# A change to a kernel

A Trainium2 kernel in raw Bass. Each change is traced through the code before it is run; then its result is given, and at the end why.

## The inputs

From the reference program:

~~~python
kernel_name = 'mk_conv_preact_d1_conv_nhwc256_65b4f3'
_drawn_inputs = setup_inputs
def setup_inputs(seed: int = 0):
    np.random.seed(seed)
    _w = jnp.asarray
    def _rec_inputs():
        import jax
        import jax.numpy as jnp
        _gk = jax.random.key(seed)
        x = -0.000125 + 0.9999 * jax.random.normal(jax.random.fold_in(_gk, 1), (2, 256, 256, 256), jnp.float32)
        return x
    x = _rec_inputs()
    def _L0_conv_setup():
        import jax, jax.numpy as jnp
        import numpy as np
        import math
        K = 3
        PAD = 1
        S = 2
        HEADS = 8
        def _unfold(z, k, pad, s):
            B, C, H, W = z.shape
            zp = jnp.pad(z, ((0, 0), (0, 0), (pad, pad), (pad, pad)))
            oh = (H + 2 * pad - k) // s + 1
            ow = (W + 2 * pad - k) // s + 1
            ri = jnp.arange(oh)[:, None] * s + jnp.arange(k)[None, :]
            rj = jnp.arange(ow)[:, None] * s + jnp.arange(k)[None, :]
            p = zp[:, :, ri, :]
            p = p[:, :, :, :, rj]
            cols = jnp.transpose(p, (0, 1, 3, 5, 2, 4)).reshape(B, C * k * k, oh * ow)
            return cols
        def _fold(cols, out_size, k, pad, s):
            B, Ckk, L = cols.shape
            C = Ckk // (k * k)
            Ho, Wo = out_size
            oh = (Ho + 2 * pad - k) // s + 1
            ow = (Wo + 2 * pad - k) // s + 1
            patches = cols.reshape(B, C, k, k, oh, ow)
            zp = jnp.zeros((B, C, Ho + 2 * pad, Wo + 2 * pad), cols.dtype)
            for ki in range(k):
                for kj in range(k):
                    zp = zp.at[:, :, ki:ki + oh * s:s, kj:kj + ow * s:s].add(patches[:, :, ki, kj])
            return zp[:, :, pad:pad + Ho, pad:pad + Wo]
        key = jax.random.key(seed)
        k1, k2, k3, k4 = jax.random.split(key, 4)
        B, H, W, C = (2, 256, 256, 256)
        kk = K * K
        x = jax.random.normal(k1, (B, H, W, C), dtype=jnp.float32)
        attn_w = jax.random.normal(k2, (K ** 4 * HEADS, C), dtype=jnp.float32) * 0.02
        attn_b = jnp.zeros((K ** 4 * HEADS,), dtype=jnp.float32)
        fan_out = kk * C
        conv_w = jax.random.normal(k3, (kk * C, C), dtype=jnp.float32) * math.sqrt(2.0 / fan_out)
        proj_w = jax.random.normal(k4, (C, C), dtype=jnp.float32) * 0.02
        proj_b = jnp.zeros((C,), dtype=jnp.float32)
        return {'x': x, 'attn_w': attn_w, 'attn_b': attn_b, 'conv_w': conv_w, 'proj_w': proj_w, 'proj_b': proj_b}
    _L0_conv_all = _L0_conv_setup()
    _L0_conv_in = {k: v for k, v in _L0_conv_all.items() if k in ('attn_w', 'attn_b', 'conv_w', 'proj_w', 'proj_b', )}
    del _L0_conv_all
    return {
        "x": x,
        "L0_conv_attn_w": _L0_conv_in["attn_w"],
        "L0_conv_attn_b": _L0_conv_in["attn_b"],
        "L0_conv_conv_w": _L0_conv_in["conv_w"],
        "L0_conv_proj_w": _L0_conv_in["proj_w"],
        "L0_conv_proj_b": _L0_conv_in["proj_b"],
    }
def setup_inputs(seed=0):
    import zlib
    import numpy as np
    out = dict(_drawn_inputs(seed))
    spreads = {'L0_conv_attn_b': (0.0, 2.0), 'L0_conv_proj_b': (0.0, 0.1)}
    factors = {'L0_conv_attn_w': 28.246}
    for name, (base, spread) in spreads.items():
        noise = np.random.default_rng([zlib.crc32(name.encode()), seed]).standard_normal(out[name].shape)
        drawn = base * np.exp(spread * noise) if base else spread * noise
        out[name] = jnp.asarray(drawn.astype(out[name].dtype))
    for name, factor in factors.items():
        out[name] = (out[name] * factor).astype(out[name].dtype)
    return out
~~~

## The kernel

This version passes the check below.

~~~python
from contextlib import ExitStack
import concourse.bass as bass
from concourse import mybir
from concourse.alu_op_type import AluOpType as ALU
F32 = mybir.dt.float32
F32R = mybir.dt.float32r
ACT = mybir.ActivationFunctionType
B, H, W, C = 2, 256, 256, 256
P = 128
HEADS, HD, Q = 8, 32, 9
GROUPS, GC = 32, 8
J = 128
NT = B * J
AHEAD = 6
BODY = 6
PF = 3 * HEADS
NF = 3 * PF
NA = Q * NF
NG, GT, GR = 10, 13, 26
KP = Q * (GT + 1)
YR = NG * GR
BANKS = ((0, 3), (3, 6), (6, 8), (8, 10))
EV = (2, 3, 5, 7, 9)
VD = 16 * NG
AD = 16 * 3
SM = 12
ZPAD = 192
SLOT = ZPAD + 264
LROW = Q * SLOT + 48
SCR = 128 * 8500
WINDOWS = ((0, 5, 0, 9, ZPAD + 48), (5, 5, 8, 11, ZPAD), (10, 4, 18, 8, ZPAD))
ODD = P + 1
KJ_AT = (1, 2, 0)
W_DMAS = 6
ZEROED = 7
EPS = 1e-5
SCALE = HD ** -0.5
STAT_W = 32
STAT_TILES = 2 * W // STAT_W
STAT_STEPS = 9
STAT_DONE = STAT_STEPS * B
class At:
    def __init__(self, i, c):
        self.i, self.c = i, c
    def __add__(self, n):
        return At(self.i, self.c + n)
def lin(t, k, m=0):
    return k * t + m if isinstance(t, int) else (BODY * k) * t.i + (k * t.c + m)
def pairs(t, k, m=0):
    return k * (t // 2) + m if isinstance(t, int) else (BODY // 2 * k) * t.i + (k * (t.c // 2) + m)
def ring(t, n):
    return (t if isinstance(t, int) else t.c) % n
def image(t):
    return (t if isinstance(t, int) else t.c) // J
def present(t):
    return (not isinstance(t, int)) or 0 <= t < NT
def is_first(t):
    return isinstance(t, int) and t % J == 0
def is_last(t):
    return isinstance(t, int) and t % J == J - 1
def run(eng, step):
    for t in range(-AHEAD, 2):
        step(t)
    with eng.Fori(0, 20) as i:
        for c in range(BODY):
            step(At(i, 2 + c))
    for t in range(122, 130):
        step(t)
    with eng.Fori(0, 20) as i:
        for c in range(BODY):
            step(At(i, 130 + c))
    for t in range(250, NT + 1):
        step(t)
def build(nc, x, conv_wt, attn_wt, attn_b, proj_wt, proj_b, avg_m, ident_m, out):
    with ExitStack() as ctx:
        def sb(name, shape, dtype=F32):
            return ctx.enter_context(nc.sbuf_tensor(name, shape, dtype))
        def ps(name, shape):
            return ctx.enter_context(nc.psum_tensor(name, shape, F32))
        def sem(name):
            return ctx.enter_context(nc.semaphore(name))
        wvh = sb("wvh", [P, 2, 3, 3, C], F32R)
        wvl = sb("wvl", [P, 2, 3, 3, C], F32R)
        wa = sb("wa", [P, 2, NA])
        wp = sb("wp", [P, 2, C])
        ab = sb("ab", [P, NA])
        pb = sb("pb", [P, C])
        ident = sb("ident", [P, P])
        gmean = sb("gmean", [P, B, GROUPS])
        vscale = sb("vscale", [P, B, 3])
        vzero = sb("vzero", [P, 1])
        cstat = sb("cstat", [P, B, 2, 2])
        pscale = sb("pscale", [P, B, 2])
        pbias = sb("pbias", [P, B, 2])
        xraw = sb("xraw", [P, 2, 2, 2, C])
        xh = sb("xh", [P, 2, 4, 2 * P + 2], F32R)
        xl = sb("xl", [P, 2, 4, 2 * P + 2], F32R)
        vtok = sb("vtok", [P, 3, Q, C])
        agvg = sb("agvg", [P, 2 * NG * (C + GR * PF)])
        tl = sb("tl", [P, 2, NA])
        half = sb("half", [P, 4, NF])
        quart = sb("quart", [P, 2, NF])
        one = sb("one", [P, 3, NF])
        slab = sb("slab", [P, 2, 2, 2 * C])
        res = sb("res", [P, 2, 2, 2 * C])
        pooled = sb("pooled", [P, 2, 2, P])
        y3 = sb("y3", [P, 2, 2, 3, YR])
        vg = agvg[:, 0:2 * NG * C].rearrange("p (k g c) -> p k g c", k=2, g=NG)
        ag = agvg[:, 2 * NG * C:].rearrange("p (k g r f) -> p k g r f", k=2, g=NG, r=GR)
        xt = [agvg[:, k * STAT_W * C:(k + 1) * STAT_W * C].rearrange("p (w c) -> p w c", c=C) for k in range(2)]
        wvt = vtok[:].rearrange("p k q c -> p (k q c)")[:, 0:2 * Q * C].rearrange(
            "p (a i j c) -> p a i j c", a=2, i=3, j=3)
        avgm = half[:].rearrange("p q f -> p (q f)")[:, 0:P]
        slabf = slab[:].rearrange("p k e f -> p (k e f)")
        resf = res[:].rearrange("p k h f -> p (k h f)")
        bn = [f.rearrange("p (t k) -> p t k", k=6) for f in
              (slabf[:, n * STAT_TILES * 6:(n + 1) * STAT_TILES * 6] if n < 16 else
               resf[:, (n - 16) * STAT_TILES * 6:(n - 15) * STAT_TILES * 6] for n in range(GROUPS))]
        used = 16 * STAT_TILES * 6
        mv = slabf[:, used:used + 2 * GROUPS].rearrange("p (g k) -> p g k", k=2)
        dev, vpart, gstd, mpart = (resf[:, used + n * GROUPS:used + (n + 1) * GROUPS] for n in range(4))
        NS = B * (C + 1)
        tlf = tl[:].rearrange("p k f -> p (k f)")
        mean_c, rstd_c = (tlf[:, n * NS:(n + 1) * NS].rearrange("p (b c) -> p b c", b=B) for n in range(2))
        psv = ps("psv", [P, 2, 512])
        psc = ps("psc", [P, 2, 2, C])
        psl = ps("psl", [P, 2, 512])
        psp = ps("psp", [P, 2, C])
        psx = ps("psx", [P, 512])
        scr = nc.dram_tensor("scr_probs", (3, SCR), F32, kind="Internal").ap()
        sstat = nc.dram_tensor("scr_stat", (B, 2, C + 1), F32, kind="Internal").ap()
        s_w = sem("s_weights")
        s_w2 = sem("s_conv_weights")
        s_wh = sem("s_conv_weights_hi")
        s_wl = sem("s_conv_weights_lo")
        s_zero = sem("s_zeroed")
        s_scr = sem("s_scratch_zeroed")
        s_xt = [sem("s_xt0"), sem("s_xt1")]
        s_bn = sem("s_bn")
        s_bnag = sem("s_bn_aggregated")
        s_st = sem("s_stat_vector")
        s_stp = sem("s_stat_pe")
        s_sta = sem("s_stat_act")
        s_std = sem("s_stat_stored")
        s_stl = sem("s_stat_loaded")
        s_ps = sem("s_pooled_scales_set")
        s_xl = [sem("s_x_loaded0"), sem("s_x_loaded1")]
        s_xm = sem("s_x_less_mean")
        s_xh = sem("s_x_hi")
        s_lo = sem("s_x_lo")
        s_vmm = sem("s_v_products")
        s_vev = sem("s_v_evacuated")
        s_vg = [sem("s_vg0"), sem("s_vg1")]
        s_sl = [sem("s_slab_loaded0"), sem("s_slab_loaded1")]
        s_pa = sem("s_slab_summed")
        s_um = sem("s_slab_transposed")
        s_pu = sem("s_pooled_evacuated")
        s_l = sem("s_logits")
        s_sm = sem("s_softmax_steps")
        s_exp = sem("s_exp")
        s_as = sem("s_probs_stored")
        s_ag = [sem("s_ag0"), sem("s_ag1")]
        s_c = sem("s_combined")
        s_ye = sem("s_y_evacuated")
        s_pj = sem("s_projected")
        s_rl = [sem("s_res_loaded0"), sem("s_res_loaded1")]
        s_rb = sem("s_res_biased")
        s_ra = sem("s_res_added")
        s_rs = [sem("s_res_stored0"), sem("s_res_stored1")]
        def wait(eng, s, v):
            if isinstance(v, int) and v <= 0:
                return
            eng.wait_ge(s, v)
        x_rows = x.rearrange("b h w c -> (b h) w c")
        def columns(a, t):
            b = image(t)
            return a[b].rearrange("(h m) w c -> m h (w c)", m=P)[:, :, bass.ds(lin(t, 2 * C, -2 * C * J * b - C), 2 * C)]
        def column(a, b, w):
            return a[b].rearrange("(h m) w c -> m h (w c)", m=P)[:, :, w * C:(w + 1) * C]
        def res_dmas(t):
            return pairs(t, 16, 16 + (16 * image(t) if ring(t, 2) == 0 else 0))
        def move_v(eng, t, first, last):
            k, r = ring(t, 2), ring(t, 3)
            wait(eng, s_vev, lin(t, EV[-1], EV[-1]))
            for g in range(first, last):
                lo, hi = max(0, GT * g - 1), min(P, GT * g + GT)
                at = Q * (lo - (GT * g - 1))
                src = vtok[lo:hi, r].rearrange("p q c -> p (q c)")
                eng.dma_start(vg[at:at + Q * (hi - lo), k, g], src).then_inc(s_vg[k], 16)
        block = ctx.enter_context(nc.Block())
        @block.sync
        def _(sp):
            sp.dma_start(avgm, avg_m).then_inc(s_w, 16)
            sp.dma_start(wvt, conv_wt.rearrange("(a p) i j o -> p a i j o", p=P)).then_inc(s_w2, 16)
            def stat_tiles(i):
                for k in range(2):
                    if not (isinstance(i, int) and i == 0):
                        sp.wait_ge(s_bn, 2 * i - 1 + k)
                    n = i % (W // STAT_W)
                    src = x.rearrange("b (a h) w c -> (b a) h (w c)", a=2)[
                        bass.ds((i // (W // STAT_W)) * 2 + k, 1), :, bass.ds(n * STAT_W * C, STAT_W * C)]
                    sp.dma_start(xt[k], src.rearrange("o h f -> (o h) f").rearrange(
                        "h (w c) -> h w c", c=C)).then_inc(s_xt[k], 16)
            stat_tiles(0)
            sp.dma_start(wa[:], attn_wt.rearrange("(a p) f -> p a f", p=P)).then_inc(s_w, 16)
            sp.dma_start(wp[:], proj_wt.rearrange("(a p) o -> p a o", p=P)).then_inc(s_w, 16)
            sp.dma_start(ab[:], attn_b.partition_broadcast(P)).then_inc(s_w, 16)
            sp.dma_start(pb[:], proj_b.partition_broadcast(P)).then_inc(s_w, 16)
            sp.dma_start(ident[:], ident_m).then_inc(s_w, 16)
            with sp.Fori(1, B * STAT_TILES // 2) as i:
                stat_tiles(i)
            sp.wait_ge(s_st, STAT_DONE)
            sp.dma_start(sstat[:, 0:1], mean_c[0:1]).then_inc(s_std, 16)
            sp.dma_start(sstat[:, 1:2], rstd_c[0:1]).then_inc(s_std, 16)
            def load_x(t):
                k = ring(t, 2)
                wait(sp, s_lo, lin(t, 1, -1))
                for a in range(2):
                    src = x_rows[bass.ds(lin(t, 2), 2), a * P:(a + 1) * P, :].rearrange("h w c -> w h c")
                    sp.dma_start(xraw[:, k, a], src).then_inc(s_xl[k], 16)
            def store_probs(t):
                k = ring(t, 2)
                wait(sp, s_sm, lin(t, SM, SM))
                dst = bass.AP(scr.tensor, ring(t, 3) * SCR + LROW + ZPAD, [[LROW, P], [SLOT, Q], [1, NF]])
                sp.dma_start(dst, tl[:, k].rearrange("p (q f) -> p q f", q=Q)).then_inc(s_as, 16)
            def load_probs(t):
                k = ring(t, 2)
                wait(sp, s_as, lin(t, 16, 16))
                for l0, m, r0, nr, at in WINDOWS:
                    src = bass.AP(scr.tensor, ring(t, 3) * SCR + l0 * LROW + at, [[SLOT, Q * m], [GT * LROW, NG], [1, nr * PF]])
                    dst = ag[Q * l0:Q * (l0 + m), k, :, r0:r0 + nr].rearrange("p g r f -> p g (r f)")
                    sp.dma_start(dst, src).then_inc(s_ag[k], 16)
            load_x(0)
            load_x(1)
            sp.wait_ge(s_std, 32)
            with nc.allow_non_contiguous_dma(reason="a few statistics"):
                for b in range(B):
                    for k in range(2):
                        sp.dma_start(cstat[:, b, k, :],
                                     sstat[b, k, 1:C + 1].rearrange("(a c) -> c a", a=2)).then_inc(s_stl, 16)
                    src = bass.AP(sstat.tensor, (2 * b + 1) * (C + 1), [[2, P], [1, 3]])
                    sp.dma_start(vscale[:, b], src).then_inc(s_stl, 16)
            sp.wait_ge(s_zero, ZEROED)
            for k in range(3):
                sp.dma_start(scr[k].rearrange("(p f) -> p f", p=P),
                             agvg[:, 2 * NG * C:2 * NG * C + SCR // P]).then_inc(s_scr, 16)
            sp.wait_ge(s_scr, 48)
            def step(t):
                if present(t + 1):
                    move_v(sp, t + 1, 0, NG // 2)
                    load_probs(t + 1)
                if present(t + 2):
                    store_probs(t + 2)
                if present(t + 5) and not (isinstance(t, int) and t + 5 < 2):
                    load_x(t + 5)
            run(sp, step)
        @block.gpsimd
        def _(pool):
            nc.gpsimd.memset(tlf[:, 0:2 * NS], 0.0).then_inc(s_zero, 1)
            nc.gpsimd.memset(y3[:], 0.0).then_inc(s_zero, 1)
            nc.gpsimd.memset(vzero[:], 0.0).then_inc(s_zero, 1)
            nc.gpsimd.memset(xh[:, :, :, P:P + 1].bitcast(F32), 0.0).then_inc(s_zero, 1)
            nc.gpsimd.memset(xl[:, :, :, P:P + 1].bitcast(F32), 0.0).then_inc(s_zero, 1)
            pool.wait_ge(s_wh, 1)
            pool.wait_ge(s_wl, 1)
            nc.gpsimd.memset(vtok[:, 0, 0:Q:3], 0.0).then_inc(s_zero, 1)
            pool.wait_ge(s_st, STAT_DONE)
            pool.wait_ge(s_w, W_DMAS * 16)
            def less_mean(t):
                k = ring(t, 2)
                wait(pool, s_xl[k], pairs(t, 32, 32))
                cols = xraw[:, k].rearrange("p a r (g c) -> p (a r) g c", c=GC)
                mean = gmean[:, image(t)].unsqueeze(1).unsqueeze(3).broadcast_to([P, 4, GROUPS, GC])
                nc.gpsimd.tensor_tensor(cols, cols, mean, ALU.subtract).then_inc(s_xm, 1)
            def load_slab(t):
                k, b = ring(t, 2), image(t)
                wait(pool, s_um, lin(t, 1, -1))
                src = x[b].rearrange("(i e) w c -> i e (w c)", e=2)[:, :, bass.ds(lin(t, 2 * C, -2 * C * J * b), 2 * C)]
                pool.dma_start(slab[:, k], src).then_inc(s_sl[k], 16)
            def sum_slab(t):
                k = ring(t, 2)
                wait(pool, s_sl[k], pairs(t, 16, 16))
                nc.gpsimd.tensor_tensor(slab[:, k, 0], slab[:, k, 0], slab[:, k, 1], ALU.add).then_inc(s_pa, 1)
                wait(pool, s_pa, lin(t, 2, 1))
                nc.gpsimd.tensor_tensor(slab[:, k, 0, 0:C], slab[:, k, 0, 0:C], slab[:, k, 0, C:2 * C],
                                        ALU.add).then_inc(s_pa, 1)
            def load_res(t):
                k = ring(t, 2)
                if not (isinstance(t, int) and t < 2):
                    wait(pool, s_rs[k], res_dmas(t + -2))
                if is_first(t):
                    b = image(t)
                    if b > 0:
                        pool.dma_start(res[:, k, :, 0:C], column(x, b - 1, W - 1)).then_inc(s_rl[k], 16)
                    pool.dma_start(res[:, k, :, C:2 * C], column(x, b, 0)).then_inc(s_rl[k], 16)
                else:
                    pool.dma_start(res[:, k], columns(x, t)).then_inc(s_rl[k], 16)
            def bias_res(t):
                k = ring(t, 2)
                n = 1 if isinstance(t, int) and t == 0 else 2
                wait(pool, s_rl[k], res_dmas(t))
                tile = res[:, k, :, (2 - n) * C:].rearrange("p h (w c) -> p h w c", c=C)
                nc.gpsimd.tensor_tensor(tile, tile, pb[:].unsqueeze(1).unsqueeze(1).broadcast_to([P, 2, n, C]),
                                        ALU.add).then_inc(s_rb, 1)
            def store_res(t):
                k = ring(t, 2)
                if is_first(t):
                    b = image(t)
                    if b > 0:
                        pool.dma_start(column(out, b - 1, W - 1), res[:, k, :, 0:C]).then_inc(s_rs[k], 16)
                    pool.dma_start(column(out, b, 0), res[:, k, :, C:2 * C]).then_inc(s_rs[k], 16)
                else:
                    pool.dma_start(columns(out, t), res[:, k]).then_inc(s_rs[k], 16)
            def step(t):
                if present(t):
                    load_res(t)
                if present(t + 4):
                    less_mean(t + 4)
                if present(t + 5):
                    sum_slab(t + 5)
                if present(t + 6):
                    load_slab(t + 6)
                if present(t + -1):
                    wait(pool, s_ra, lin(t, 2))
                if present(t):
                    bias_res(t)
                if present(t + -1):
                    store_res(t + -1)
            run(pool, step)
            pool.wait_ge(s_rs[0], res_dmas(NT - 2))
            pool.dma_start(res[:, 0, :, 0:C], column(x, B - 1, W - 1)).then_inc(s_rl[0], 16)
            pool.wait_ge(s_rl[0], res_dmas(NT - 2) + 16)
            nc.gpsimd.tensor_tensor(res[:, 0, :, 0:C], res[:, 0, :, 0:C],
                                    pb[:].unsqueeze(1).broadcast_to([P, 2, C]), ALU.add).then_inc(s_rb, 1)
            pool.wait_ge(s_ra, 2 * NT + 1)
            pool.dma_start(column(out, B - 1, W - 1), res[:, 0, :, 0:C]).then_inc(s_rs[0], 16)
            pool.wait_ge(s_rs[1], res_dmas(NT - 1))
            pool.wait_ge(s_rs[0], res_dmas(NT - 2) + 16)
        @block.tensor
        def _(pe):
            pe.wait_ge(s_w, W_DMAS * 16)
            for b in range(B):
                pe.wait_ge(s_st, STAT_STEPS * b + 1)
                nc.tensor.matmul(psx[:, 0:GROUPS], avgm, mpart, start=True, stop=True).then_inc(s_stp, 1)
                pe.wait_ge(s_st, STAT_STEPS * b + 5)
                nc.tensor.matmul(psx[:, 0:GROUPS], avgm, vpart, start=True, stop=True).then_inc(s_stp, 1)
            def product(t, bank, at, row, ki, n):
                k = ring(t, 2)
                first = (ODD - 1, 0, ODD)[ki]
                kj = slice(0, 2) if n == 2 else slice(2, 3)
                terms = [(x_part, w_part, a) for a in range(2)
                         for x_part, w_part in ((xl, wvh), (xh, wvl), (xh, wvh))]
                for m, (x_part, w_part, a) in enumerate(terms):
                    last = nc.tensor.matmul(psv[:, bank, at * C:(at + n) * C],
                                            x_part[:, k, 2 * a + row, first:first + P],
                                            w_part[:, a, ki, kj].rearrange("p j c -> p (j c)"),
                                            start=(m == 0), stop=(m == len(terms) - 1))
                return last
            def v_group(t, i):
                bank = (ring(t, 2) + i) % 2
                if i == 0:
                    wait(pe, s_lo, lin(t, 1, 1))
                wait(pe, s_vev, lin(t, 9, EV[i - 2]) if i >= 2 else lin(t, 9, EV[3 + i] - 9))
                if i == 0:
                    product(t, bank, 0, 0, 0, 1)
                    last = product(t, bank, 1, 0, 1, 1)
                elif i == 1:
                    last = product(t, bank, 0, 0, 2, 1)
                else:
                    last = product(t, bank, 0, 1, i - 2, 2)
                last.then_inc(s_vmm, 1)
            def logits(t):
                k = ring(t, 2)
                wait(pe, s_pu, lin(t, 1, 1))
                wait(pe, s_sm, lin(t, SM, 1 - SM))
                for n in range(2):
                    for a in range(2):
                        last = nc.tensor.matmul(psl[:, n, 0:NA // 2], pooled[:, k, a],
                                                wa[:, a, n * (NA // 2):(n + 1) * (NA // 2)],
                                                start=(a == 0), stop=(a == 1))
                last.then_inc(s_l, 1)
            def combine(t, s):
                k = ring(t, 2)
                if s == 0:
                    wait(pe, s_vg[k], pairs(t, VD, VD))
                    wait(pe, s_ag[k], pairs(t, AD, AD))
                wait(pe, s_ye, lin(t, 4, s - 1))
                g0, g1 = BANKS[s]
                for g in range(g0, g1):
                    probs = ag[0:KP, k, g].rearrange("p r (n j) -> p n r j", n=HEADS)
                    for n in range(HEADS):
                        part = slice(HD * (n % 4), HD * (n % 4) + HD)
                        last = nc.tensor.matmul(psc[part, s % 2, n // 4, 3 * GR * (g - g0):3 * GR * (g - g0 + 1)],
                                                vg[0:KP, k, g, n * HD:(n + 1) * HD], probs[:, n],
                                                start=True, stop=True, skip_group_check=True)
                last.then_inc(s_c, 1)
            def project(t, h):
                k = ring(t, 2)
                wait(pe, s_ye, lin(t, 4, 4))
                wait(pe, s_ra, lin(t, 2, h))
                for n in range(2):
                    for a in range(2):
                        last = nc.tensor.matmul(psp[:, n], y3[:, k, a, n, 1 + h * P:1 + (h + 1) * P], wp[:, a],
                                                start=(a == 0), stop=(a == 1))
                last.then_inc(s_pj, 1)
            def transpose_slab(t):
                k = ring(t, 2)
                wait(pe, s_pa, lin(t, 2, 2))
                wait(pe, s_pu, lin(t, 1))
                for a in range(2):
                    last = nc.tensor.transpose(psx[:, a * P:(a + 1) * P], slab[:, k, 0, a * P:(a + 1) * P], ident[:])
                last.then_inc(s_um, 1)
            pe.wait_ge(s_st, STAT_DONE)
            pe.wait_ge(s_wl, 1)
            pe.wait_ge(s_zero, ZEROED)
            def step(t):
                here, ahead = present(t), present(t + 2)
                if here:
                    combine(t, 0)
                if ahead:
                    v_group(t + 2, 0)
                if present(t + 4):
                    transpose_slab(t + 4)
                if here:
                    combine(t, 1)
                if present(t + -1):
                    project(t + -1, 0)
                if ahead:
                    v_group(t + 2, 1)
                if here:
                    combine(t, 2)
                if present(t + 3):
                    logits(t + 3)
                if here:
                    combine(t, 3)
                if ahead:
                    v_group(t + 2, 2)
                if present(t + -1):
                    project(t + -1, 1)
                if ahead:
                    v_group(t + 2, 3)
                    v_group(t + 2, 4)
            run(pe, step)
            pe.wait_ge(s_ye, 4 * NT)
            pe.wait_ge(s_ra, 2 * NT)
            for h in range(2):
                for a in range(2):
                    last = nc.tensor.matmul(psp[:, h], y3[:, 1, a, 2, 1 + h * P:1 + (h + 1) * P], wp[:, a],
                                            start=(a == 0), stop=(a == 1))
            last.then_inc(s_pj, 1)
        def halves(a, k):
            lead = a[:, k]
            return bass.AP(lead.tensor, lead.offset, [list(lead.ap[0]), list(lead.ap[1]), [ODD, 2], [1, P]])
        def by_parity(k):
            return xraw[:, k].rearrange("p a r (l e) -> p (a r) e l", e=2)
        @block.scalar
        def _(act):
            act.wait_ge(s_w2, 16)
            nc.scalar.activation(wvh[:], wvt, ACT.Copy).then_inc(s_wh, 1)
            for b in range(B):
                act.wait_ge(s_st, STAT_STEPS * b + 6)
                nc.scalar.activation(gstd, gstd, ACT.Sqrt).then_inc(s_sta, 1)
            def x_hi(t):
                k = ring(t, 2)
                wait(act, s_xm, lin(t, 1, 1))
                wait(act, s_vmm, lin(t, 5, -5))
                nc.scalar.activation(halves(xh, k), by_parity(k), ACT.Copy).then_inc(s_xh, 1)
            def v_out(t, i):
                k, bank = ring(t, 3), (ring(t, 2) + i) % 2
                b = image(t)
                wait(act, s_vmm, lin(t, 5, i + 1))
                if i == 2:
                    wait(act, s_vg[ring(t, 2)], pairs(t, VD))
                if i < 2:
                    for n in range(2 - i):
                        ki = 2 * i + n
                        nc.scalar.activation(vtok[:, k, 3 * ki + 1], psv[:, bank, n * C:(n + 1) * C], ACT.Copy,
                                             scale=vscale[:, b, ki:ki + 1]).then_inc(s_vev, 1)
                else:
                    ki = i - 2
                    nc.scalar.activation(vtok[:, k, 3 * ki + 2], psv[:, bank, 0:C], ACT.Copy,
                                         scale=vscale[:, b, ki:ki + 1]).then_inc(s_vev, 1)
                    nc.scalar.activation(vtok[:, (k + 1) % 3, 3 * ki], psv[:, bank, C:2 * C], ACT.Copy,
                                         scale=vzero[:] if is_last(t) else vscale[:, b, ki:ki + 1]).then_inc(s_vev, 1)
            def exp(t):
                k = ring(t, 2)
                wait(act, s_sm, lin(t, SM, 6))
                nc.scalar.activation(tl[:, k], tl[:, k], ACT.Exp, scale=SCALE).then_inc(s_exp, 1)
            def pool_out(t):
                k, b = ring(t, 2), image(t)
                wait(act, s_um, lin(t, 1, 1))
                wait(act, s_l, lin(t, 1, -1))
                for a in range(2):
                    last = nc.scalar.activation(pooled[:, k, a], psx[:, a * P:(a + 1) * P], ACT.Identity,
                                                scale=pscale[:, b, a:a + 1], bias=pbias[:, b, a:a + 1])
                last.then_inc(s_pu, 1)
            act.wait_ge(s_ps, 3)
            act.wait_ge(s_zero, ZEROED)
            def step(t):
                ahead = present(t + 2)
                if present(t + 3):
                    x_hi(t + 3)
                if present(t + 1):
                    move_v(act, t + 1, NG // 2, NG)
                if ahead:
                    v_out(t + 2, 0)
                if present(t + 4):
                    pool_out(t + 4)
                if ahead:
                    v_out(t + 2, 1)
                    v_out(t + 2, 2)
                if present(t + 3):
                    exp(t + 3)
                if ahead:
                    v_out(t + 2, 3)
                    v_out(t + 2, 4)
            run(act, step)
        @block.vector
        def _(dve):
            def image_stats(b):
                with dve.Fori(b * STAT_TILES // 2, (b + 1) * STAT_TILES // 2) as i:
                    for k in range(2):
                        dve.wait_ge(s_xt[k], 16 * (i + 1))
                        tile = xt[k].rearrange("p w (g c) -> p g w c", g=GROUPS)
                        for n in range(GROUPS):
                            last = nc.vector.bn_stats(
                                bn[n][:, bass.ds(2 * (i - b * STAT_TILES // 2) + k, 1)].rearrange("p a k -> p (a k)"),
                                tile[:, n])
                        last.then_inc(s_bn, 1)
                base = STAT_STEPS * b
                dve.wait_ge(s_bn, STAT_TILES * (b + 1))
                for n in range(GROUPS):
                    last = nc.vector.bn_aggr(mv[:, n], bn[n].rearrange("p t k -> p (t k)"))
                last.then_inc(s_bnag, 1)
                dve.wait_ge(s_bnag, b + 1)
                nc.vector.tensor_copy(mpart, mv[:, :, 0]).then_inc(s_st, 1)
                dve.wait_ge(s_stp, 2 * b + 1)
                nc.vector.tensor_copy(gmean[:, b], psx[:, 0:GROUPS]).then_inc(s_st, 1)
                dve.wait_ge(s_st, base + 2)
                nc.vector.tensor_tensor(dev, mpart, gmean[:, b], ALU.subtract).then_inc(s_st, 1)
                dve.wait_ge(s_st, base + 3)
                nc.vector.tensor_tensor(dev, dev, dev, ALU.mult).then_inc(s_st, 1)
                dve.wait_ge(s_st, base + 4)
                nc.vector.tensor_tensor(vpart, dev, mv[:, :, 1], ALU.add).then_inc(s_st, 1)
                dve.wait_ge(s_stp, 2 * b + 2)
                nc.vector.tensor_scalar(gstd, psx[:, 0:GROUPS], EPS, None, ALU.add).then_inc(s_st, 1)
                dve.wait_ge(s_sta, b + 1)
                nc.vector.reciprocal(gstd, gstd).then_inc(s_st, 1)
                dve.wait_ge(s_st, base + 7)
                for dst, src in ((mean_c, gmean[:, b]), (rstd_c, gstd)):
                    nc.vector.tensor_copy(dst[:, b, 1:C + 1].rearrange("p (g c) -> p g c", c=GC),
                                          src.unsqueeze(2).broadcast_to([P, GROUPS, GC])).then_inc(s_st, 1)
                dve.wait_ge(s_st, base + STAT_STEPS)
            dve.wait_ge(s_w2, 16)
            dve.wait_ge(s_wh, 1)
            nc.vector.tensor_tensor(wvl[:], wvt, wvh[:].bitcast(F32), ALU.subtract).then_inc(s_wl, 1)
            dve.wait_ge(s_zero, 1)
            for b in range(B):
                image_stats(b)
            nc.vector.memset(agvg[:], 0.0).then_inc(s_zero, 1)
            dve.wait_ge(s_stl, 16 * 3 * B)
            nc.vector.tensor_scalar(pscale[:], cstat[:, :, 1], 0.25, None, ALU.mult).then_inc(s_ps, 1)
            nc.vector.tensor_tensor(pbias[:], cstat[:, :, 0], cstat[:, :, 1], ALU.mult).then_inc(s_ps, 1)
            dve.wait_ge(s_ps, 2)
            nc.vector.tensor_scalar(pbias[:], pbias[:], -1.0, None, ALU.mult).then_inc(s_ps, 1)
            dve.wait_ge(s_w, W_DMAS * 16)
            def over_q(a):
                return a.unsqueeze(1).broadcast_to([P, Q, NF])
            def x_lo(t):
                k = ring(t, 2)
                wait(dve, s_xh, lin(t, 1, 1))
                nc.vector.tensor_tensor(halves(xl, k), by_parity(k), halves(xh, k).bitcast(F32),
                                        ALU.subtract).then_inc(s_lo, 1)
            def softmax_in(t):
                k = ring(t, 2)
                lg = tl[:, k].rearrange("p (q f) -> p q f", q=Q)
                wait(dve, s_l, lin(t, 1, 1))
                wait(dve, s_as, lin(t, 16, -16))
                nc.vector.tensor_tensor(tl[:, k].rearrange("p (a f) -> p a f", a=2), psl[:, :, 0:NA // 2],
                                        ab[:].rearrange("p (a f) -> p a f", a=2), ALU.add).then_inc(s_sm, 1)
                dve.wait_ge(s_sm, lin(t, SM, 1))
                nc.vector.tensor_tensor(half[:], lg[:, 0:4], lg[:, 4:8], ALU.max).then_inc(s_sm, 1)
                dve.wait_ge(s_sm, lin(t, SM, 2))
                nc.vector.tensor_tensor(quart[:], half[:, 0:2], half[:, 2:4], ALU.max).then_inc(s_sm, 1)
                dve.wait_ge(s_sm, lin(t, SM, 3))
                nc.vector.tensor_tensor(one[:, 0], quart[:, 0], quart[:, 1], ALU.max).then_inc(s_sm, 1)
                dve.wait_ge(s_sm, lin(t, SM, 4))
                nc.vector.tensor_tensor(one[:, 1], one[:, 0], lg[:, 8], ALU.max).then_inc(s_sm, 1)
                dve.wait_ge(s_sm, lin(t, SM, 5))
                nc.vector.tensor_tensor(lg, lg, over_q(one[:, 1]), ALU.subtract).then_inc(s_sm, 1)
            def softmax_out(t):
                k = ring(t, 2)
                e = tl[:, k].rearrange("p (q f) -> p q f", q=Q)
                wait(dve, s_exp, lin(t, 1, 1))
                nc.vector.tensor_tensor(half[:], e[:, 0:4], e[:, 4:8], ALU.add).then_inc(s_sm, 1)
                dve.wait_ge(s_sm, lin(t, SM, 7))
                nc.vector.tensor_tensor(quart[:], half[:, 0:2], half[:, 2:4], ALU.add).then_inc(s_sm, 1)
                dve.wait_ge(s_sm, lin(t, SM, 8))
                nc.vector.tensor_tensor(one[:, 0], quart[:, 0], quart[:, 1], ALU.add).then_inc(s_sm, 1)
                dve.wait_ge(s_sm, lin(t, SM, 9))
                nc.vector.tensor_tensor(one[:, 1], one[:, 0], e[:, 8], ALU.add).then_inc(s_sm, 1)
                dve.wait_ge(s_sm, lin(t, SM, 10))
                nc.vector.reciprocal(one[:, 2], one[:, 1]).then_inc(s_sm, 1)
                dve.wait_ge(s_sm, lin(t, SM, 11))
                nc.vector.tensor_tensor(e, e, over_q(one[:, 2]), ALU.mult).then_inc(s_sm, 1)
            def y_out(t, s):
                k = ring(t, 2)
                g0, g1 = BANKS[s]
                rows, n = slice(GR * g0, GR * g1), GR * (g1 - g0)
                y = psc[:, s % 2, :, 0:3 * n].rearrange("p a (r j) -> p a j r", j=3)
                wait(dve, s_c, lin(t, 4, s + 1))
                if s == 0:
                    wait(dve, s_pj, lin(t, 2, -2))
                    wait(dve, s_ye, lin(t, 4))
                if is_first(t):
                    if image(t):
                        nc.vector.tensor_copy(y3[:, k, :, 0, rows], y3[:, 1 - k, :, 2, rows])
                else:
                    nc.vector.tensor_tensor(y3[:, k, :, 0, rows], y[:, :, 0], y3[:, 1 - k, :, 2, rows], ALU.add)
                nc.vector.tensor_copy(y3[:, k, :, 1:3, rows], y[:, :, 1:3]).then_inc(s_ye, 1)
            def res_add(t, h):
                k = ring(t, 2)
                n = 1 if isinstance(t, int) and t == 0 else 2
                wait(dve, s_rb, lin(t, 1, 1))
                wait(dve, s_pj, lin(t, 2, h + 1))
                tile = res[:, k, h, (2 - n) * C:].rearrange("p (w c) -> p w c", c=C)
                nc.vector.tensor_tensor(tile, psp[:, 2 - n:], tile, ALU.add).then_inc(s_ra, 1)
            dve.wait_ge(s_zero, ZEROED)
            def step(t):
                here, behind = present(t), present(t + -1)
                if here:
                    y_out(t, 0)
                if present(t + 3):
                    x_lo(t + 3)
                if here:
                    y_out(t, 1)
                if behind:
                    res_add(t + -1, 0)
                if here:
                    y_out(t, 2)
                if present(t + 3):
                    softmax_in(t + 3)
                if here:
                    y_out(t, 3)
                if behind:
                    res_add(t + -1, 1)
                if present(t + 3):
                    softmax_out(t + 3)
            run(dve, step)
            dve.wait_ge(s_rb, NT + 1)
            dve.wait_ge(s_pj, 2 * NT + 1)
            nc.vector.tensor_tensor(res[:, 0, :, 0:C], psp[:], res[:, 0, :, 0:C], ALU.add).then_inc(s_ra, 1)
def kernel(**inputs):
    import numpy as np
    import concourse.bacc as bacc
    from concourse.bass_utils import run_bass_kernel_spmd
    conv_wt = np.asarray(inputs["L0_conv_conv_w"]).reshape(3, 3, C, C)[:, [2, 0, 1]].transpose(3, 0, 1, 2)
    attn_wt = np.asarray(inputs["L0_conv_attn_w"]).reshape(HEADS, 3, 3, Q, C).transpose(4, 3, 1, 0, 2).reshape(C, NA)
    attn_b = np.asarray(inputs["L0_conv_attn_b"]).reshape(HEADS, 3, 3, Q).transpose(3, 1, 0, 2).reshape(NA)
    arrays = {
        "x": np.asarray(inputs["x"]), "conv_wt": conv_wt, "attn_wt": attn_wt, "attn_b": attn_b,
        "proj_wt": np.asarray(inputs["L0_conv_proj_w"]).T, "proj_b": np.asarray(inputs["L0_conv_proj_b"]),
        "avg_m": np.full((P, P), 1.0 / P, np.float32),
        "ident_m": np.eye(P, dtype=np.float32),
    }
    arrays = {f"in_{k}": np.ascontiguousarray(v) for k, v in arrays.items()}
    nc = bacc.Bacc("TRN2", target_bir_lowering=False, num_devices=1)
    args = [nc.dram_tensor(k, v.shape, F32, kind="ExternalInput").ap() for k, v in arrays.items()]
    out = nc.dram_tensor("out_y", (B, H, W, C), F32, kind="ExternalOutput").ap()
    build(nc, *args, out)
    r = run_bass_kernel_spmd(nc, [arrays], core_ids=[0])
    return r.results[0]["out_y"]
~~~

## The check

Each version is built for the chip and then run in the instruction-level simulator with its race detector on. The run must end, and the outputs must be finite and agree with the reference within bounds. A version can fail by a data race, a semaphore race, a deadlock, NaN or inf, wrong values, a read of memory that it has not written, or a refusal by the build. The simulator fills memory that was never written with NaN and refuses most reads of bytes that still belong to an earlier tile.

## Change 1, to the kernel above

~~~diff
--- before.py
+++ after.py
@@ -22,13 +22,9 @@
 BANKS = ((0, 3), (3, 6), (6, 8), (8, 10))
 EV = (2, 3, 5, 7, 9)
 VD = 16 * NG
-AD = 16 * 3
+AD = 16 * (GT + 1)
 SM = 12
-ZPAD = 192
-SLOT = ZPAD + 264
-LROW = Q * SLOT + 48
-SCR = 128 * 8500
-WINDOWS = ((0, 5, 0, 9, ZPAD + 48), (5, 5, 8, 11, ZPAD), (10, 4, 18, 8, ZPAD))
+SCR = 128 * 664
 ODD = P + 1
 KJ_AT = (1, 2, 0)
 W_DMAS = 6
@@ -221,14 +217,16 @@
             def store_probs(t):
                 k = ring(t, 2)
                 wait(sp, s_sm, lin(t, SM, SM))
-                dst = bass.AP(scr.tensor, ring(t, 3) * SCR + LROW + ZPAD, [[LROW, P], [SLOT, Q], [1, NF]])
-                sp.dma_start(dst, tl[:, k].rearrange("p (q f) -> p q f", q=Q)).then_inc(s_as, 16)
+                dst = bass.AP(scr.tensor, ring(t, 3) * SCR + NA, [[NA, P], [1, NA]])
+                sp.dma_start(dst, tl[:, k]).then_inc(s_as, 16)
             def load_probs(t):
                 k = ring(t, 2)
                 wait(sp, s_as, lin(t, 16, 16))
-                for l0, m, r0, nr, at in WINDOWS:
-                    src = bass.AP(scr.tensor, ring(t, 3) * SCR + l0 * LROW + at, [[SLOT, Q * m], [GT * LROW, NG], [1, nr * PF]])
-                    dst = ag[Q * l0:Q * (l0 + m), k, :, r0:r0 + nr].rearrange("p g r f -> p g (r f)")
+                for n in range(GT + 1):
+                    lo, hi = max(0, 2 * n - 2), min(GR, 2 * n + 1)
+                    at = ring(t, 3) * SCR + n * NA + (lo - (2 * n - 2)) * PF
+                    src = bass.AP(scr.tensor, at, [[NF, Q], [GT * NA, NG], [1, (hi - lo) * PF]])
+                    dst = ag[Q * n:Q * (n + 1), k, :, lo:hi].rearrange("p g r f -> p g (r f)")
                     sp.dma_start(dst, src).then_inc(s_ag[k], 16)
             load_x(0)
             load_x(1)
@@ -248,6 +246,7 @@
             def step(t):
                 if present(t + 1):
                     move_v(sp, t + 1, 0, NG // 2)
+                if present(t + 1):
                     load_probs(t + 1)
                 if present(t + 2):
                     store_probs(t + 2)
~~~

### Trace

1. The hunks in order.
 - Constants: `AD` goes from 48 to `16 * (GT + 1)` = 224. `ZPAD`, `SLOT`, `LROW` and `WINDOWS` go. `SCR` becomes 128 * 664 = 84992.
 - `store_probs`: the destination is now `[[NA, P], [1, NA]]` at `ring(t, 3) * SCR + NA`, and the source is `tl[:, k]`.
 - `load_probs`: three window DMAs become 14, one per line n, writing `ag` partitions 9n..9n+8 and rows `lo:hi`, each adding 16 to `s_ag[k]`.
 - `step`: a second `if present(t + 1)` guards `load_probs`.

2. Removed names. `LROW`, `SLOT`, `ZPAD` and `WINDOWS` occurred only in `store_probs` and `load_probs`, and both are rewritten. `SCR` remains in the `scr` declaration and in the zero fill. No name is left undefined.

3. Scratch layout. NF = 72 and NA = 648. Partition m is stored at 648 + 648m, so line l holds partition l-1. The last store ends at 648 * 129 = 83592, and line 0 is never stored. The highest read is n = 13, g = 9: line 13 + 117 = 130, offset 84240. Adding q = 8 gives 84816. Its length is (26-24) * 24 = 48, so it ends at 84864, below 84992. For n = 12, line 129 ends at 83592 + 576 + 72 = 84240. All reads stay inside one ring slot.

4. Are lines 0, 129 and 130 written before they are read? The fill takes `agvg[:, 2 * NG * C:2 * NG * C + SCR // P]`, which is 664 columns on 128 partitions, exactly 84992 elements per slot. `agvg` is memset by DVE and sp passes `sp.wait_ge(s_zero, ZEROED)` first. Seven increments exist: six from gpsimd and one from DVE. `sp.wait_ge(s_scr, 48)` holds the first `store_probs`. These lines therefore read zeros, with neither NaN nor a DRAM race.

5. Row mapping. Group g, local line n is image line 13g - 1 + n, the same map as `move_v` (`at = Q * (lo - (GT * g - 1))`). Stored line index 13g + n matches the source offset `n * NA` plus `GT * NA` per group. Line i feeds y index 2i + ki, so inside group g it is r = 2n - 2 + ki.
 - n = 0: lo = 0, hi = 1, offset 2 * 24 = 48, so only ki = 2 is loaded.
 - n = 6: lo = 10, hi = 13, offset 0, 72 elements, all three ki.
 - n = 13: lo = 24, hi = 26, 48 elements, ki = 0 and 1.
 Within a q the order is (ki, head, kj) with PF = 24 per ki, from the host transpose of `attn_wt`. `combine` reads `"p r (n j) -> p n r j"`, consistent with one r per ki. The missing ki = 2 of n = 13 belongs to r = 26, which is the next group's r = 0 through its own n = 1 (2n-2 = 0, same image line 13g+13-1). Image line 13(g+1)-1 is n = 13 of group g and n = 0 of group g+1: the former takes ki 0,1 and the latter ki 2. Line 13(g+1) is only n = 1 of group g+1. Each contribution is counted once.

6. What fills `ag` outside the band? The former windows brought zeros from the padding on every trip; now no DMA writes, for example, partitions 0..8, r = 5. `combine` reads all 26 rows on 126 partitions. Those bytes come from `nc.vector.memset(agvg[:], 0.0)`, issued after both `image_stats` calls, so after the `xt` tiles are finished with. The stat loads were complete: DVE waited on `s_xt`. Later writers are `load_probs`, always at the same bands for both k, and `move_v`, which stays in the first 5120 columns. Zeros persist, and PE is ordered by `pe.wait_ge(s_zero, ZEROED)`. The dependence on the memset is sound.

7. Edge lines. Group 0, n = 0 pairs zero probabilities (line 0) with unwritten-by-DMA `vg` rows 0..8, zero from the memset. Group 9 has n = 12 and 13 for partitions 128 and 129: `hi = min(P, ...)` leaves `vg` zero there, and lines 129 and 130 are zero. The products are finite zeros.

8. Semaphore count. There are 14 DMAs of 16, so 224 per trip, and `wait(pe, s_ag[k], pairs(t, AD, AD))` asks 224 at t = 0 and t = 1, 448 at t = 2, and 128 * 224 = 28672 at t = 254. In the loop the step is 3 * 224 = 672 per iteration for three same-parity trips: consistent. Could another trip's increments fill a wait? `load_probs(t+2)` for the same k is issued after `move_v(sp, t+2)` waits `s_vev` 9(t+3), which needs `v_group(t+2, 4)`, issued on PE after `combine(t, 3)`, itself after the t wait. No two rounds overlap. The peak of 28672 exceeds the 20480 of `s_vg`; the Trainium skill's DMA page does not say what a semaphore can hold. It stays below 32768, so a signed 16-bit count would still hold it.

9. Overwriting `ag`. `load_probs(t+1)` writes the buffer that `combine(t-1)` read. The same `s_vev` wait covers it: `v_group(t+1, 4)` comes after `combine(t-1, 3)`, and matmuls complete in program order per the Trainium skill's TensorE page. The split `if` keeps `move_v` before `load_probs` on sp, so the order survives.

10. DRAM reuse. `load_probs(t+1)` waits `s_as` 16(t+2), which needs stores 0..t+1; store t+2 is issued after that wait, so the count is exact. `store_probs(t+2)` rewrites the slot read by `load_probs(t-1)`. It waits `s_sm` 12(t+3), and on DVE `softmax_out(t+2)` in step t-1 follows `y_out(t-1, 0)`, which waits `s_c` from `combine(t-1, 0)`, which waited all 224 for t-1. All 14 reads have landed. At t+2 = 3 this reads: the store into slot 0 follows the load for t = 0.

11. DMA legality. Each load is 9 partitions by 10 by 24..72 elements, last dim contiguous, and (r f) merges since f is dense. Both sides count 9 * 10 * len. Partitions enter through dim 0 only. Descriptors are about 90 per DMA, far from 65,535. Nine partitions put nine engines to work, yet HWDGE still brings the semaphore to 16. The store is [128, 648] on both sides. The 14 destinations lie on disjoint partitions.

12. Weighing. No fault was found. The riskiest new access is PE reading `ag` outside the band, closed by the `agvg` memset with `pe.wait_ge(s_zero, ZEROED)`; next is the larger `s_ag` total of 28672. The forecast is that the version passes.

Verdict before the run: it passes the check (chance of passing: 91 in 100).

### Result

The version passed the check. It also gave the right result on a Trainium2 chip.

## Why change 1 passed

A near version failed with a semaphore race:

~~~text
SemaphoreRace: SP (I-134) increments semaphore 133:s_probs_stored from 16 to 32 and is not ordered after DVE (I-8312)'s wait for it >= 16, which can be met by SP (I-123) (incremented it to 16) and also by this update: on hardware the wait may pass after either.
~~~

From that version to this one:

~~~diff
--- before.py
+++ after.py
@@ -247,8 +247,8 @@
                 if present(t + 1):
                     move_v(sp, t + 1, 0, NG // 2)
+                if present(t + 1):
+                    load_probs(t + 1)
                 if present(t + 2):
                     store_probs(t + 2)
-                if present(t + 1):
-                    load_probs(t + 1)
                 if present(t + 5) and not (isinstance(t, int) and t + 5 < 2):
                     load_x(t + 5)
~~~

The tightest place is `s_as`, shared by all `store_probs` DMAs. In `softmax_in(2)`, `wait(dve, s_as, lin(t, 16, -16))` asks for 16 before `tl[:, 0]` is rewritten, so 16 must mean that store 0 has landed.

In step t = -1, `load_probs(0)` runs first. Its `wait(sp, s_as, lin(t, 16, 16))` holds SP until 16, and only then is `store_probs(1)` issued. In general the load waits for 16(t+2), the total of stores 0 to t+1, before store t+2 goes out. At most one store is in flight, so each value has one meaning.

The near version puts `store_probs(t + 2)` ahead of `load_probs(t + 1)`. Store 1 then waits only on `s_sm`, which does not follow store 0's completion. The message fits: I-123 (likely store 0) takes the count to 16, I-134 (likely store 1) takes it to 32, and DVE's wait for 16 can be met by either.

The rule on what may meet the wait comes from the message. The Trainium skill's DMA page supports it: a DMA posts its increments from engines that finish independently, and two DMAs in flight on one semaphore can fill a count before the earlier has landed. The near version on a chip: not run.

The trace in hindsight. Step 10 decided it: "store t+2 is issued after that wait, so the count is exact". It did not quote DVE's `softmax_in` wait, the one the near version's message names.

Step 2 is false in "occurred only in `store_probs` and `load_probs`": `ZPAD` and `SLOT` also stood in the definitions of `SLOT`, `LROW` and `WINDOWS`, all deleted, so no name is left undefined.

Step 5 is false in "through its own n = 1": image line 13(g+1)-1 reaches the next group's r = 0 through n = 0 with ki = 2 (-2 + 2 = 0); n = 1 is the next line, with ki = 0. The step's own later sentences have it right.

The chip result settles step 8's doubt about a total of 28672 on `s_ag`.

To carry over. When a change reorders or regroups DMA calls on a queue whose stores share one semaphore, check, for every engine's wait on that semaphore, that each store the wait does not count is ordered after the wait or after the stores it counts; a wait for the earlier stores' full count before the next store is issued gives the second.
